# A change to a kernel

A Trainium2 kernel in raw Bass. Each change is traced through the code before it is run; then its result is given, and at the end why.

## The inputs

The reference program's inputs, by name, type and shape:

~~~text
x: float32 [2, 1024, 256]
ctx_512: float32 [2, 77, 128]
g_xattn: float32 [2]
g_ffn: float32 [2]
L0_xattn_Wq: float32 [256, 256]
L0_xattn_bq: float32 [256]
L0_xattn_Wk: float32 [128, 256]
L0_xattn_bk: float32 [256]
L0_xattn_Wv: float32 [128, 256]
L0_xattn_bv: float32 [256]
L0_ffn_w1: float32 [256, 1024]
L0_ffn_b1: float32 [1024]
L0_ffn_w2: float32 [1024, 256]
L0_ffn_b2: float32 [256]
L1_xattn_Wq: float32 [256, 256]
L1_xattn_bq: float32 [256]
L1_xattn_Wk: float32 [128, 256]
L1_xattn_bk: float32 [256]
L1_xattn_Wv: float32 [128, 256]
L1_xattn_bv: float32 [256]
L1_xattn_Wo: float32 [256, 256]
L1_xattn_bo: float32 [256]
L1_ffn_wg: float32 [256, 8]
L1_ffn_w1: float32 [8, 256, 1024]
L1_ffn_b1: float32 [8, 1024]
L1_ffn_w2: float32 [8, 1024, 256]
L1_ffn_b2: float32 [8, 256]
~~~

## The kernel

This version passes the check below. Parts that the changes do not touch are left out, as marked.

~~~python
from contextlib import ExitStack
import concourse.bass as bass
from concourse import mybir
F32 = mybir.dt.float32
F32R = mybir.dt.float32r
BF16 = mybir.dt.bfloat16
I32 = mybir.dt.int32
U32 = mybir.dt.uint32
ALU = mybir.AluOpType
ACT = mybir.ActivationFunctionType
AX_X = mybir.AxisListType.X
P = 128
# ... lines 13 to 19 left out
ROUNDS = ([(0, c) for c in range(4)] + [(1, c) for c in range(4)]
          + [(2, 0), (2, 1), (2, 2), (3, 0), (2, 3), (3, 1), (3, 2), (3, 3), (3, 4)])
PIECES = [(0, 4), (4, 4), (8, 4), (12, 2), (14, 2)]
APPLY_AT, COLUMNS_AT, TOP_AT = {7: 0, 11: 1, 15: 2}, {1: 0, 4: 1, 8: 2, 12: 3}, {7: 0, 11: 1, 13: 2, 16: 3}
HIGH_AT = [1, 3, 5, 7, 9, 11, 13, 14]
LAG, LAG_B = 3, 4
def bcast(ap, shape):
    return ap.to_broadcast(shape)
def flamingo_gated_two_layers(nc, x, ctx_512, g_xattn, g_ffn,
                              Wq0, bq0, Wk0, bk0, Wv0, bv0, w1_0, b1_0, w2_0, b2_0,
                              Wq1, bq1, Wk1, bk1, Wv1, bv1, Wo1, bo1, wg, w1, b1, w2, b2, out):
    B, S, D = x.shape
    KEYS, CD = ctx_512.shape[1:]
    FF = w1_0.shape[1]
    NE = wg.shape[1]
    TOK = B * S
    NT = TOK // P
    NC = NT // 4
    KD = D // P
    PAIRS = FF // (2 * P)
    HEADS, HD = 16, D // 16
    HH = HEADS // KD
# ... lines 42 to 51 left out
    NS = 8
# ... lines 53 to 58 left out
    with ExitStack() as ctx:
        def sb(name, shape, dt=F32):
            return ctx.enter_context(nc.sbuf_tensor(name, shape, dt))
        def sem(name):
            return ctx.enter_context(nc.semaphore(name))
# ... lines 64 to 67 left out
        xn = sb("xn", [P, 2, 4, D])
        xT_hi = sb("xT_hi", [P, 2, KD, 512], F32R)
        xT_lo = sb("xT_lo", [P, 2, KD, 512], F32R)
# ... lines 71 to 75 left out
        wq_hi = sb("wq_hi", [P, KD, D], F32R)
        wq_lo = sb("wq_lo", [P, KD, D], F32R)
# ... lines 78 to 83 left out
        NBR = 4 + 8 + 8 * NE + 8
        biasT = sb("biasT", [P, NBR])
        ident = sb("ident", [P, P])
# ... lines 87 to 95 left out
        nmaxC = sb("nmaxC", [P, 2, HEADS])
# ... lines 97 to 106 left out
        PS = ctx.enter_context(nc.psum_tensor("PS", [P, 8, 512], F32))
        BK0, BQ0, B1_0, B1 = 0, 2, 4, 12
        BQ1, BK1, BV1, BO1 = [B1 + 8 * NE + 2 * i for i in range(4)]
# ... lines 110 to 156 left out
        eC = view(0, 2, HEADS, KEYS)
        eT = view(2464, 2 * KJ, P)
        qT = view(4096, KD, 512)
# ... lines 160 to 164 left out
        Kpar = kv[:, 0:8 * KEYS].rearrange("p (m b h k) -> p m b h k", m=KD, b=2, h=2)
# ... lines 166 to 193 left out
        places = small_take(P).bitcast(BF16).rearrange("p (n j) -> p n j", j=2)
# ... lines 195 to 218 left out
        T = PS[:, 0:2, :]
        H = PS[:, 2:6, :].rearrange("p (s f) n -> p s f n", s=2)
        O = PS[:, 6:8, :].rearrange("p b (t d) -> p (b t) d", d=D)
# ... lines 222 to 234 stand in the diff
        b0_loaded = sem("b0_loaded")
        v0_loaded = sem("v0_loaded")
# ... lines 237 to 269 left out
        xn_ready = sem("xn_ready")
        xn_saved = [sem(f"xn_saved{s}") for s in range(2)]
        tr_ready = sem("tr_ready")
        minus_ready = sem("minus_ready")
        rest_ready = sem("rest_ready")
        xhi_ready = sem("xhi_ready")
        xlo_ready = sem("xlo_ready")
# ... lines 277 to 298 left out
        q_ready = sem("q_ready")
        q_copied = sem("q_copied")
        c_scores = sem("c_scores")
        c_max = sem("c_max")
        c_shift = sem("c_shift")
# ... lines 304 to 307 left out
        c_copB = sem("c_copB")
# ... lines 309 to 311 left out
        c_ctcopied = sem("c_ctcopied")
        c_wo = sem("c_wo")
        c_wofree = sem("c_wofree")
# ... lines 315 to 341 left out
        def round_of(stage, c):
            return ROUNDS.index((stage, c))
        NR = len(ROUNDS)
# ... lines 345 to 351 left out
        def x_ready(eng, stage, c):
            if stage == 0:
                eng.wait_ge(x_loaded[c], 16)
            elif stage == 1:
                eng.wait_ge(x1_ready, 4 * (c + 1))
            elif stage == 2:
                eng.wait_ge(x2_ready, c + 1)
            else:
                eng.wait_ge(x3_ready, PIECES[c][0] + PIECES[c][1])
        def round_used(eng, r):
            s, c = ROUNDS[r] if r < NR else (4, 0)
            if s == 0:
                eng.wait_ge(a_scores, c + 1)
# ... lines 365 to 378 stand in the diff
            r = NR + (n if e == 0 else e + 1)
            return e, p, first, count, r
# ... lines 381 to 387 left out
        PLACES = [(j, h) for j in range(KJ) for h in range(HH) if KEYS * h < min(P * (j + 1), HK) and KEYS * (h + 1) > P * j]
        @block.sync
        def _(sp):
            def later(dst, src):
                sp.dma_start(dst, src).then_inc(setup_loaded, 16)
            def load_x(c):
                sp.dma_start(xr[:, 4 * c:4 * c + 4, :], xf[:, 4 * c:4 * c + 4, :]).then_inc(x_loaded[c], 16)
            def for_v0(dst, src):
                sp.dma_start(dst, src).then_inc(v0_loaded, 16)
            def rows(src):
                return src.rearrange("(r p) -> r p", p=P)
            load_x(0)
            sp.dma_start(wq0_sb, Wq0.rearrange("(k p) e -> p k e", p=P)).then_inc(wq0_loaded, 16)
            load_x(1)
            sp.dma_start(wv1_sb, Wv1).then_inc(v1_loaded, 16)
# ... lines 403 to 428 left out
            def save(d):
                r = round_of(3, d)
                i, n = tiles_of(r)
                sp.wait_ge(x3_ready, i + n)
                sp.dma_start(out_tiles[:, i:i + n, :], xr[:, i:i + n, :]).then_inc(out_init, 16)
                sp.wait_ge(xn_ready, r + 1)
                sp.dma_start(normed_tiles[:, i:i + n, :], xn[:, r % 2, 0:n, :]).then_inc(xn_saved[r % 2], 16)
            load_unit(0)
            load_unit(1)
            for dst, src in ((wq1_raw, Wq1), (wg_raw[:, :, :], wg)):
                sp.dma_start(dst, src.rearrange("(k p) e -> p k e", p=P)).then_inc(query_loaded, 16)
            for dst, src in ((wo[:, :, 0:D], Wo1.rearrange("(k p) e -> p k e", p=P)),
                             (b2_raw, b2_0.partition_broadcast(33)),
                             (bo_row[0:1, :], bo1.rearrange("(r p) -> r p", r=1))):
                sp.dma_start(dst, src).then_inc(late_loaded, 16)
            def place_values(j, h):
                a, b = max(KEYS * h, P * j), min(KEYS * (h + 1), P * (j + 1))
                heads = slice(HD * h, HD * h + HD)
# ... lines 447 to 451 left out
            sp.wait_ge(v1_copied, 1)
            sp.wait_ge(vblk_zeroed, 1)
# ... lines 454 to 458 left out
            load_unit(2 * PAIRS + 1)
            load_unit(2 * PAIRS + 2)
# ... lines 461 to 467 stand in the diff
            save(4)
            for u in range(3 * PAIRS, (NE + 1) * PAIRS):
                load_unit(u)
        @block.gpsimd
        def _(pool):
            def link(ins, n=[0]):
                n[0] += 1
                ins.then_inc(pool_chain, 1)
                pool.wait_ge(pool_chain, n[0])
# ... lines 477 to 484 left out
            pool.affine_select(out=headmask, in_=headmask, compare_op=ALU.is_ge, fill=0.0,
                               base=HD - 1, pattern=[[HD, HH]], channel_multiplier=-1).then_inc(consts_made, 1)
# ... lines 487 to 514 left out
            pool.tensor_tensor(pick_row, bcast(ident[:, 0:8].unsqueeze(2), [P, 8, P]),
                               bcast(ident[:, 32:40].unsqueeze(2), [P, 8, P]), ALU.add).then_inc(pick_ready, 1)
            power(0)
            power(1)
            pool.wait_ge(xn_ready, 2)
# ... lines 520 to 534 left out
            pool.iota(tile_of, pattern=[[0, 2], [1, NT]], base=0, channel_multiplier=0, **flag).then_inc(rt_consts, 1)
            pool.iota(places, pattern=[[1, P], [0, 2]], base=0, channel_multiplier=0, **flag).then_inc(rt_consts, 1)
            pool.iota(part1, pattern=[[1, 1]], base=1, channel_multiplier=1, **flag).then_inc(rt_consts, 1)
# ... lines 538 to 544 stand in the diff
            low_beside(1, 4)
            power(round_of(2, 2))
            low_beside(2, 6)
            power(round_of(3, 0))
            low_beside(3, 8)
            power(round_of(2, 3))
            low_beside(4, 10)
            power(round_of(3, 1))
# ... lines 553 to 558 left out
            def gather(i):
# ... lines 560 to 563 left out
                pool.wait_ge(tr_ready, turns_to(NR + i - 2))
# ... lines 565 to 570 left out
            def scatter(e):
# ... lines 572 to 575 left out
                for j in range(4):
                    a = 4 * e + j
                    pool.wait_ge(y_ready, a + 1)
                    pool.indirect_dma_start(out_rows,
                                            bass.IndirectOffsetOnAxis(ap=dst_idx[:, a:a + 1].bitcast(U32), axis=0),
                                            yD[:, e % 2, j, :], None, bounds_check=TOK - 1, oob_is_err=False,
                                            compute_op=ALU.add).then_inc(added, 16)
# ... lines 583 to 590 left out
        def _(act):
            def link(ins, n=[0]):
                n[0] += 1
                ins.then_inc(act_chain, 1)
                act.wait_ge(act_chain, n[0])
            def x_hi(r):
                act.wait_ge(tr_ready, turns_to(r))
                if r >= 2:
# ... lines 599 to 604 stand in the diff
            def x_copy(r):
                act.wait_ge(tr_ready, r + 1)
                if r >= 2:
                    round_used(act, r - 2)
                act.activation((xT_even, xT_odd)[r % 2], T, ACT.Copy).then_inc(xlo_ready, 1)
            def high_parts(u):
# ... lines 611 to 616 left out
                act.activation(w_hi[:, u % RING, :, :, :].rearrange("p a b c -> p (a b c)"),
                               w_raw[:, u % 2, :, :, :].rearrange("p a b c -> p (a b c)"),
                               ACT.Copy).then_inc(w_hi_ready, 1)
# ... lines 620 to 624 left out
            act.activation(ctxT, PS[:, 2, 0:2 * KEYS].rearrange("p (b k) -> p b k", b=2), ACT.Copy).then_inc(ctx_copied, 1)
            act.wait_ge(setup_psum, 2)
            act.activation(biasT[:, 0:4], PS[:, 4, 320:324], ACT.Copy).then_inc(ctx_copied, 1)
            act.wait_ge(ctx_copied, 2)
            for m in range(KD):
                ins = act.activation(KT0[:, m, :], PS[:, 4, m * 2 * KEYS:(m + 1) * 2 * KEYS], ACT.Identity,
                                     bias=biasT[:, BK0 + m:BK0 + m + 1])
            ins.then_inc(kt_copied, 1)
            act.wait_ge(setup_psum, 3)
            act.activation(wqT, PS[:, 3, :].rearrange("p (k d) -> p k d", k=KD), ACT.Copy).then_inc(wqT_copied, 1)
# ... lines 635 to 637 left out
            act.activation(bq_hl, PS[0:33, 5, 0:2 * KEYS].rearrange("p (b k) -> p b k", b=2), ACT.Copy).then_inc(kw_copied, 1)
# ... lines 639 to 657 left out
            def second_keys():
# ... lines 659 to 665 left out
                for m in range(KD):
                    for h in range(2):
                        act.activation(Kpar[:, m, :, h, :], PS[:, 5, m * 2 * KEYS:(m + 1) * 2 * KEYS]
                                       .rearrange("p (b k) -> p b k", b=2), ACT.Identity, scale=par[:, h:h + 1],
                                       bias=parbk[:, h, m:m + 1]).then_inc(keys_placed, 1)
            for c in range(NC):
# ... lines 672 to 680 left out
                act.activation(eAT[0:KEYS, :], ATA[c % 2][0:KEYS, :], ACT.Copy).then_inc(a_trcopied, 1)
# ... lines 682 to 684 left out
            def apply(r):
                act.wait_ge(shift_ready, 1 if r < 2 * NC else 2)
                act.wait_ge(tr_ready, turns_to(r - 2))
# ... lines 688 to 690 left out
                for i in range(4):
                    ins = act.activation(xn[:, r % 2, i, :], xr[:, 4 * c + i, :], ACT.Identity,
                                         bias=shift_by[:, r % 4, i:i + 1], scale=rstd[:, r % NS, i:i + 1])
                ins.then_inc(xn_ready, 1)
            def apply_last():
# ... lines 696 to 698 left out
                act.wait_ge(tr_ready, turns_to(r - 2))
                act.wait_ge(xn_saved[r % 2], 16 * saves_before(r))
                for i in range(n):
                    ins = act.activation(xn[:, r % 2, i, :], xr[:, first + i, :], ACT.Identity,
                                         bias=shift_by[:, r % 4, i:i + 1], scale=rstd[:, r % NS, i:i + 1])
                ins.then_inc(xn_ready, 1)
            def to_grid(g):
# ... lines 706 to 708 left out
                act.activation(aB[:, g % 2, :, :], H[:, g % 2, :, :], ACT.Identity,
                               bias=small[:, 18:19]).then_inc(grid_ready, 1)
            def ffn_output(c):
# ... lines 712 to 722 stand in the diff
                r = NC + g // PAIRS + 1
                if g < NB_PAIRS:
# ... lines 725 to 729 left out
                    act.activation(g0B[:, g % 2, :, :], kB[:, g % 2, :, :], ACT.Gelu,
                                   bias=small[:, 16:17]).then_inc(gelu_ready, 1)
                    act.activation(kB[:, g % 2, :, :], kB[:, g % 2, :, :], ACT.Gelu,
                                   bias=small[:, 17:18]).then_inc(gelu_ready, 1)
                    if g + 1 < NB_PAIRS:
                        to_grid(g + 1)
                    if g == PAIRS - 1:
                        act.wait_ge(bo_psum, 1)
                        act.activation(bo_bc[:, :], T[:, 0, 0:D + NE], ACT.Copy).then_inc(bo_ready, 1)
                        act.activation(woT, T[:, 1, :], ACT.Copy).then_inc(woT_copied, 1)
                    if g == PAIRS + 2:
                        act.wait_ge(wp_psum, 1)
                        act.activation(wo[:, :, D:D + NE], T[:, 0, 0:KD * NE].rearrange("p (k e) -> p k e", k=KD),
                                       ACT.Copy, scale=tg[:, 1:2]).then_inc(wp_ready, 1)
                    if g == 2 * PAIRS + 2:
# ... lines 745 to 751 stand in the diff
                    if k >= 4:
                        act.wait_ge(hT_used, k - 3)
                    act.activation(hT_hi[:, k % 4, :, :], hB[:, k % 2, :, :].bitcast(I32), ACT.Copy,
# ... lines 755 to 757 left out
                if g < NB_PAIRS:
                    if g % PAIRS == 0:
                        x_hi(r)
# ... lines 761 to 764 left out
            def copy_logits(c):
                act.wait_ge(lgT_ready, c + 1)
                if c >= 1:
                    act.wait_ge(lg_ready, c)
                act.activation(lgT[0:NE, :], T[0:NE, 0, :], ACT.Copy).then_inc(lgT_copied, 1)
            for t in range(NT + 2):
                if 1 <= t <= NT:
# ... lines 772 to 775 left out
                    act.activation(eT[:, 0:4, :], AT0.rearrange("p (j n) -> p j n", j=4),
                                   ACT.Copy).then_inc(c_copA, 1)
                    act.wait_ge(c_trB, s + 1)
                    act.activation(eT[:, 4:8, :], AT1.rearrange("p (j n) -> p j n", j=4),
                                   ACT.Copy).then_inc(c_copB, 1)
                    act.wait_ge(c_trA, 2 * s + 2)
                    n = HK - (KJ - 1) * P
# ... lines 783 to 804 stand in the diff
                        act.wait_ge(hT_used, NB_PAIRS)
                    if t in HIGH_AT:
# ... lines 807 to 810 left out
            act.activation(sel_tok[:, 0, :, :, :], onehotA, ACT.Copy, scale=part1).then_inc(rt_sel, 1)
# ... lines 812 to 814 left out
            for G in range(NG):
# ... lines 816 to 819 left out
                for f in range(2):
                    col = B1 + 8 * e + 2 * p + f
                    act.activation(gD[:, G % 2, f, 0:P * n], H[:, G % 2, f, 0:P * n], ACT.Gelu,
                                   bias=biasT[:, col:col + 1]).then_inc(e_gelu, 1)
# ... lines 824 to 829 left out
        def _(dve):
# ... lines 831 to 835 left out
            def link(ins):
                dve.wait_ge(dve_chain, mark(ins))
# ... lines 838 to 845 left out
            def variances(r, ins):
# ... lines 847 to 853 left out
                dve.tensor_scalar(ve[:, r % NS, 0:n], mv[:, r % NS, 0:n, 1], LN_EPS, None,
                                  ALU.add).then_inc(var_ready, 1)
# ... lines 856 to 859 left out
            def apply(r):
                dve.wait_ge(rstd_ready, r + 1)
                if r >= 2:
                    dve.wait_ge(tr_ready, turns_to(r - 2))
# ... lines 864 to 866 left out
                for i in range(n):
                    ins = dve.tensor_scalar(xn[:, r % 2, i, :], xr[:, first + i, :],
                                            mv[:, r % NS, i, 0:1], rstd[:, r % NS, i:i + 1],
                                            ALU.subtract, ALU.mult)
                ins.then_inc(xn_ready, 1)
            def x_lo(r):
# ... lines 873 to 878 stand in the diff
            link(dve.memset(small[:, 18:19], GRID8))
            link(dve.memset(bias_hl.bitcast(F32), 0.0))
# ... lines 881 to 883 left out
            dve.tensor_reduce(par, headmask.rearrange("p (s h) -> p h s", h=2), AX_X, ALU.add).then_inc(par_ready, 1)
            dve.tensor_copy(Vblk[:, :, :, P:P + HH], bcast(rowmask.unsqueeze(2), [P, KJ, 4, HH]))
# ... lines 886 to 891 left out
            dve.tensor_tensor(bq_hl[32:33], PS[32:33, 5, 0:2 * KEYS].rearrange("p (b k) -> p b k", b=2),
                              bq_hl[32:33].bitcast(F32),
                              ALU.subtract).then_inc(bq_ready, 1)
            apply(1)
            stats(2)
            def split_first_bias():
# ... lines 898 to 900 left out
                dve.tensor_tensor(bias_hl[32:40, :], b1_rows[32:40, :], bias_hi[32:40, :].bitcast(F32),
                                  ALU.subtract).then_inc(bias_split, 1)
            def split_queries():
                dve.wait_ge(query_loaded, 32)
                link(dve.tensor_copy(wq_hi[:, :, :], wq1_raw))
                dve.tensor_tensor(wq_lo[:, :, :], wq1_raw, wq_hi[:, :, :].bitcast(F32),
                                  ALU.subtract).then_inc(late_split, 1)
            def centre_gate():
                dve.wait_ge(bo_ready, 1)
                dve.scalar_tensor_tensor(out=wg_raw[:, :, :],
                                         in0=bcast(bo_bc[:, D:D + NE].unsqueeze(1), [P, KD, NE]), scalar=-1.0 / D,
                                         in1=wg_raw[:, :, :], op0=ALU.mult, op1=ALU.add).then_inc(wg_ready, 1)
                dve.tensor_scalar(bo_unit[:, :], biasT[:, BO1:BO1 + KD], tg[:, 1:2], None, ALU.mult).then_inc(wg_ready, 1)
# ... lines 914 to 927 left out
            def shifts(r, n):
                dve.wait_ge(rstd_ready, r + n)
                here = slice(r % 4, r % 4 + n)
# ... lines 931 to 974 left out
            def interpolate(g):
                k = kB[:, g % 2, :, :]
                dve.wait_ge(gelu_ready, 2 * (g + 1))
                dve.tensor_tensor(k, k, g0B[:, g % 2, :, :], ALU.subtract).then_inc(rise_ready, 1)
# ... lines 979 to 982 left out
            def quantise(g):
# ... lines 984 to 986 left out
                dve.scalar_tensor_tensor(out=hB[:, g % 2, :, :].bitcast(I32), in0=g0B[:, g % 2, :, :], scalar=256.0,
                                         in1=kB[:, g % 2, :, :], op0=ALU.mult, op1=ALU.add).then_inc(quant_ready, 1)
            def low_half(g):
# ... lines 990 to 992 left out
                dve.scalar_tensor_tensor(out=hT_lo[:, g % 4, :, :], in0=hB[:, g % 2, :, :].bitcast(I32),
                                         scalar=2.0 ** -8, in1=hT_hi[:, g % 4, :, :].bitcast(F32),
                                         op0=ALU.mult, op1=ALU.subtract).then_inc(hlo_ready, 1)
            def ffn_residual(c):
                dve.wait_ge(o_free, c + 1)
                dve.scalar_tensor_tensor(out=xr[:, 4 * c:4 * c + 4, :], in0=xn[:, (c + 1) % 2, :, :].bitcast(I32),
                                         scalar=tg_unit,
# ... lines 1000 to 1021 stand in the diff
                    segment(g)
                    if g % PAIRS == PAIRS - 1 and g > PAIRS:
# ... lines 1024 to 1063 left out
            def heads_logits(s):
                dve.wait_ge(lg_copied, s // 4 + 1)
                dve.tensor_tensor(logits[:, s, :], yC[:, s % 2, D:D + NE], logits[:, s, :], ALU.add).then_inc(lg_added, 1)
            def rows_logits(c):
                r = round_of(2, c)
                here = slice(4 * c, 4 * c + 4)
# ... lines 1070 to 1073 left out
            def top_two(c):
                first, n = PIECES[c]
                here = slice(first, first + n)
# ... lines 1077 to 1086 left out
                for k in range(2):
                    ins = dve.tensor_tensor(mask_bf[:, :, k, here].rearrange("p e t -> p t e"),
                                            bcast(ixf[:, k, here].unsqueeze(2), [P, n, NE]),
                                            bcast(iota_e.unsqueeze(1), [P, n, NE]), ALU.is_equal)
                return ins
            for t in range(NT + 2):
# ... lines 1093 to 1095 left out
                if t == 2:
                    ffn_residual(NC - 1)
                if t < NT:
# ... lines 1099 to 1105 stand in the diff
                    apply(round_of(3, 3))
                if 1 <= t <= NT:
                    normalise(t - 1)
# ... lines 1109 to 1121 left out
                if t == NT - 1:
                    stats(round_of(3, 3))
                if t in COLUMNS_AT:
                    rows_logits(COLUMNS_AT[t])
                if 3 <= t < 15:
                    r = round_of(3, (t - 3) // 4)
                    ins = row_stats(r, (t - 3) % 4)
                    if t % 4 == 2:
# ... lines 1130 to 1135 stand in the diff
            dve.wait_ge(x3_ready, first + 1)
            dve.bn_stats(st[:, r4 % 2, 0, :], xr[:, first, :])
# ... lines 1138 to 1153 left out
            dve.tensor_scalar(ve[:, r4 % NS, 0:n], mv[:, r4 % NS, 0:n, 1], LN_EPS, None, ALU.add).then_inc(var_ready, 1)
# ... lines 1155 to 1167 left out
            def rows_hot(part):
                here = slice(4 * part, 4 * part + 4)
# ... lines 1170 to 1257 left out
            for G in range(NG + LAG):
                if G < NG:
# ... lines 1260 to 1264 left out
                    if G == 6:
# ... lines 1266 to 1268 left out
                        dve.tensor_tensor(slot_gate[:, :], slot_gate[:, :], slot_sums[:, 0:32], ALU.add).then_inc(gates_read, 1)
# ... lines 1270 to 1275 left out
        def _(pe):
            def split_mm(o, lhs, rhs, start, stop, skip=False):
                (lh, ll), (rh, rl) = lhs, rhs
                pe.matmul(o, lh, rh, start=start, stop=False, skip_group_check=skip)
                pe.matmul(o, lh, rl, start=False, stop=False, skip_group_check=skip)
                return pe.matmul(o, ll, rh, start=False, stop=stop, skip_group_check=skip)
            def transpose_x(r):
                if r < NR:
                    pe.wait_ge(xn_ready, r + 1)
                T_free()
                turned[0] += 1
                for i in range(tiles_of(r)[1]):
                    if r >= NR:
                        e = r - NR
                        pe.wait_ge(gathered[e % 2][i], 16 * sum(1 for q in range(e % 2, e + 1, 2) if INPUTS[q][2] > i))
                    for k in range(KD):
                        o, i_n = T[:, k, P * i:P * i + P], xn[:, r % 2, i, P * k:P * k + P]
                        if NC < r <= 2 * NC:
                            ins = pe.matmul(o, i_n, ident[:, :], start=(i == 0), stop=False, is_transpose=True,
                                            skip_group_check=True)
                        else:
                            ins = pe.transpose(o, i_n, ident[:, :])
# ... lines 1298 to 1303 stand in the diff
            def T_free():
# ... lines 1305 to 1311 stand in the diff
                    pe.wait_ge(lg_copied, logit_rows[0])
            def keep_warm(bank, n):
                for _ in range(n):
                    pe.matmul(PS[:, bank, :].rearrange("p (a b) -> p a b", a=4), ones_bf[:, :],
                              bcast(ones_bf[:, :].unsqueeze(1), [P, 4, P]), start=True, stop=True)
# ... lines 1317 to 1466 left out
            def project(g, only=None):
# ... lines 1468 to 1481 left out
                for i in range(tile, tile + count) if only is None else [only]:
                    for f in range(2):
# ... lines 1484 to 1488 left out
                        ins = split_mm(O_last[:, 0, :] if alone and i == 3 else O[:, i, :], h, w, first, last, skip=True)
                    if i == 2 and g == NB_PAIRS + NG - 1:
# ... lines 1491 to 1519 stand in the diff
                pe.wait_ge(minus_ready, 1)
                for k in range(KD):
                    ins = pe.matmul(T[:, k, :], minus_ident, xT_hi[:, r % 2, k, :], start=False, stop=True,
                                    skip_group_check=True)
                ins.then_inc(rest_ready, 1)
# ... lines 1525 to 1537 stand in the diff
                        attend_values(NC - 1)
                    if g == PAIRS - 1:
                        output_bias()
# ... lines 1541 to 1562 left out
            def logits_columns(c):
# ... lines 1564 to 1566 left out
                for k in range(KD):
                    ins = split_mm(T[0:NE, 0, :], (wg_hi[:, k, :], wg_lo[:, k, :]), xT(r, k), k == 0, k == KD - 1)
                ins.then_inc(lgT_ready, 1)
                logit_chunks[0] += 1
            def logits_rows(c):
                pe.wait_ge(lgT_copied, c + 1)
                for i in range(4):
                    ins = pe.transpose(LG[:, i, :], lgT[0:NE, P * i:P * i + P], ident[0:NE, 0:NE])
                ins.then_inc(lg_ready, 1)
# ... lines 1576 to 1584 stand in the diff
            def turn(s, q, dst):
                m, j = divmod(ORDER[q], KJ)
                n = min(P, HK - j * P)
                e = eC[:, s % 2, :, :].rearrange("p h k -> p (h k)")
                return pe.transpose(dst[0:n, :], e[:, m * HK + j * P:m * HK + j * P + n], ident[:, :])
            for t in range(1, NT + 2):
                c = t // 4
                s = t - 1
                if 1 <= t <= NT:
# ... lines 1594 to 1606 stand in the diff
                        pe.wait_ge(o_free, NC)
                    if s >= 2:
                        pe.wait_ge(c_wofree, s - 1)
# ... lines 1610 to 1628 stand in the diff
                    b = s // (NT // 2)
                    if s >= 1:
                        pe.wait_ge(c_conc, s)
# ... lines 1632 to 1634 left out
                    for q, jj in enumerate(ORDER):
                        if q == 4:
# ... lines 1637 to 1651 stand in the diff
                    for k in range(KD):
# ... lines 1653 to 1658 stand in the diff
            pe.wait_ge(rt_rank, 1)
            pe.wait_ge(consts_made, 7)
            marks = mask_bf[:, :, :, :].rearrange("p e k t -> p (e k t)")
            shifted = marks.rearrange("p (e s) -> p e s", e=NE)[:, :, 0:2 * NT - 1]
            pe.matmul(PS[:, 5, 0:256], ones_bf[:, :], marks, start=True, stop=False)
            pe.matmul(PS[:, 5, 0:256], tri[:, :], marks, start=False, stop=False)
            pe.matmul(PS[:, 5, 0:256].rearrange("p (e s) -> p e s", e=NE)[:, :, 1:2 * NT], tri_up[:, :], shifted,
# ... lines 1666 to 1705 left out
def kernel(**inputs):
# ... lines 1707 to 1711 left out
    for name in _INS:
        a = np.ascontiguousarray(inputs[name])
        arrays[f"in_{name}"] = a
        args.append(nc.dram_tensor(f"in_{name}", a.shape, mybir.dt.from_np(a.dtype), kind="ExternalInput").ap())
# ... lines 1716 to 1719 left out
~~~

## The check

Each version is built for the chip and then run in the instruction-level simulator with its race detector on. The run must end, and the outputs must be finite and agree with the reference within bounds. A version can fail by a data race, a semaphore race, a deadlock, NaN or inf, wrong values, a read of memory that it has not written, or a refusal by the build. The simulator fills memory that was never written with NaN and refuses most reads of bytes that still belong to an earlier tile.

## Change 1, to the kernel above

~~~diff
--- before.py
+++ after.py
@@ -222,13 +222,14 @@
         SA_pad = [PS[:, 2 + 2 * i, 0:4 * KP].rearrange("p (t n) -> p t n", t=4) for i in range(2)]
         SA = [s[:, :, 0:KEYS] for s in SA_pad]
         ATA = [PS[:, 3 + 2 * i, :] for i in range(2)]
-        SC = PS[:, 2:5, :]
+        TQ = PS[:, 0, :]
+        SC = PS[:, 1:5, :]
         AT0, AT1, PV = PS[:, 5, :], PS[:, 6, :], PS[:, 7, 0:2 * (P + HH)]
         O_last = PS[:, 1:2, 0:D]
         slot_sums = PS[:, 7, 0:96]
-        LG = PS[:, 1, 0:4 * NE].rearrange("p (t e) -> p t e", t=4)
-        def score_set(i):
-            return [pair for pair in (i, 3 + i, 6 + i) if pair < HEADS // 2]
+        LG = TQ[:, 0:4 * NE].rearrange("p (t e) -> p t e", t=4)
+        def scored(m):
+            return SC[:, :, 2 * KEYS * m:2 * KEYS * m + 2 * KEYS].rearrange("p b (h k) -> p b h k", h=2)
         x_loaded = [sem(f"x_loaded{c}") for c in range(NC)]
         ctx_loaded = sem("ctx_loaded")
         wq0_loaded = sem("wq0_loaded")
@@ -365,14 +366,20 @@
             elif s == 1:
                 eng.wait_ge(hid_ready, PAIRS * (c + 1))
             elif s == 2:
-                eng.wait_ge(q_ready, c + 1)
+                eng.wait_ge(q_ready, KD * (c + 1))
                 eng.wait_ge(lgT_ready, c + 1)
             elif s == 3:
                 eng.wait_ge(lgT_ready, NC)
             else:
                 eng.wait_ge(hid_ready, NB_PAIRS + PAIRS * (r - NR + 1))
         def turns_to(r):
-            return sum(1 for q in range(r + 1) if q >= NR or ROUNDS[q][0] != 3)
+            return sum(halves_of(q) for q in range(r + 1))
+        def halves_of(r):
+            if r >= NR or ROUNDS[r][0] < 2 or ROUNDS[r] == (2, 0):
+                return 1
+            return 2 if ROUNDS[r][0] == 2 else 0
+        def half_turned(half):
+            return TQ.rearrange("p (k n) -> p k n", k=KD), slice(256 * half, 256 * half + 256)
         def step_of(G):
             n, p = divmod(G, PAIRS)
             e, first, count = BLOCKS[n]
@@ -461,7 +468,7 @@
             save(1)
             load_unit(2 * PAIRS + 3)
             save(2)
-            sp.wait_ge(c_scores, 3 * NT)
+            sp.wait_ge(c_scores, NT)
             sp.dma_start(b2e_bc, b2.rearrange("e d -> (e d)").partition_broadcast(P)
                          .rearrange("p (e d) -> p e d", e=NE)).then_inc(b2e_loaded, 16)
             save(3)
@@ -538,7 +545,7 @@
             link(pool.memset(notfirst, 1.0))
             pool.memset(notfirst[:, :, 0:1], 0.0).then_inc(rt_consts, 1)
             def low_beside(i, t):
-                pool.wait_ge(c_max, t + 1)
+                pool.wait_ge(c_max, KD * t + 1)
                 low_parts(PAIRS + i)
             power(round_of(2, 1))
             low_beside(0, 2)
@@ -599,6 +606,12 @@
                     round_used(act, r - 2)
                 n = P * tiles_of(r)[1]
                 act.activation(xT_hi[:, r % 2, :, 0:n], T[:, :, 0:n], ACT.Copy).then_inc(xhi_ready, 1)
+            def x_hi_half(r, half):
+                act.wait_ge(tr_ready, turns_to(r) - 1 + half)
+                if half == 0:
+                    round_used(act, r - 2)
+                turned, columns = half_turned(half)
+                act.activation(xT_hi[:, r % 2, :, columns], turned, ACT.Copy).then_inc(xhi_ready, 1)
             def x_rest(r):
                 act.wait_ge(rest_ready, r - NC)
                 act.activation(xT_lo[:, r % 2, :, :], T, ACT.Copy).then_inc(xlo_ready, 1)
@@ -712,11 +725,10 @@
                 act.wait_ge(hT_used, PAIRS * (c + 1))
                 act.wait_ge(tr_ready, NC + c + 2)
                 act.activation(xn[:, (c + 1) % 2, :, :].bitcast(I32), O, ACT.Copy, scale=256.0).then_inc(o_free, 1)
-            def copy_queries(c):
-                act.wait_ge(q_ready, c + 1)
-                for m in range(KD):
-                    act.activation(qT[:, m, :], T[:, m, :], ACT.Identity,
-                                   bias=biasT[:, BQ1 + m:BQ1 + m + 1]).then_inc(q_copied, 1)
+            def copy_queries(c, m):
+                act.wait_ge(q_ready, KD * c + m + 1)
+                act.activation(qT[:, m, :], T[:, m, :] if c == 0 else TQ, ACT.Identity,
+                               bias=biasT[:, BQ1 + m:BQ1 + m + 1]).then_inc(q_copied, 1)
             act.activation(minus_ident, ident[:, :], ACT.Copy, scale=-1.0).then_inc(minus_ready, 1)
             to_grid(0)
             for g in range(NB_PAIRS + 1):
@@ -745,7 +757,8 @@
                         act.wait_ge(wp_psum, 2)
                         act.activation(bo_bc[:, D:D + NE], T[:, 0, 0:NE], ACT.Copy).then_inc(wp_ready, 1)
                 if g == NB_PAIRS:
-                    copy_queries(0)
+                    for m in range(KD):
+                        copy_queries(0, m)
                 if g >= 1:
                     k = g - 1
                     act.wait_ge(quant_ready, k + 1)
@@ -783,22 +796,23 @@
                     act.activation(eT[0:n, 8:10, :], AT0[0:n, 0:2 * P].rearrange("p (j n) -> p j n", j=2),
                                    ACT.Copy).then_inc(c_copA, 1)
                 c = t // 4
-                if t % 4 == 2 and c + 1 < NC:
-                    x_hi(round_of(2, c + 1))
-                if t % 4 == 3 and c + 1 < NC:
-                    copy_queries(c + 1)
-                if t in COLUMNS_AT:
-                    copy_logits(COLUMNS_AT[t])
                 if t >= 2:
                     s = t - 2
                     act.wait_ge(c_ctr, s + 1)
                     act.activation(concT[:, s % 2, :, :], AT0[:, 256:512].rearrange("p (k n) -> p k n", k=2),
                                    ACT.Copy).then_inc(c_ctcopied, 1)
                 if t < NT:
-                    for i, heads in enumerate((slice(0, 12), slice(12, 16))):
-                        act.wait_ge(c_shift, 2 * t + 1 + i)
+                    for m in range(KD):
+                        heads = slice(HH * m, HH * m + HH)
+                        act.wait_ge(c_shift, KD * t + m + 1)
                         act.activation(eC[:, t % 2, heads, :], eC[:, t % 2, heads, :], ACT.Exp, scale=HD ** -0.5
                                        ).then_inc(c_exp, 1)
+                        if t % 4 == 2 and c + 1 < NC:
+                            x_hi_half(round_of(2, c + 1), m)
+                        if t % 4 == 3 and c + 1 < NC:
+                            copy_queries(c + 1, m)
+                        if m == 0 and t in COLUMNS_AT:
+                            copy_logits(COLUMNS_AT[t])
                     if t == 0:
                         ffn_output(NC - 1)
                     if t == 1:
@@ -873,6 +887,11 @@
                 dve.wait_ge(xhi_ready, turns_to(r) - NC)
                 n = P * tiles_of(r)[1]
                 dve.tensor_tensor(xT_lo[:, r % 2, :, 0:n], T[:, :, 0:n], xT_hi[:, r % 2, :, 0:n].bitcast(F32),
+                                  ALU.subtract).then_inc(xlo_ready, 1)
+            def x_lo_half(r, half):
+                dve.wait_ge(xhi_ready, turns_to(r) - NC - 1 + half)
+                turned, columns = half_turned(half)
+                dve.tensor_tensor(xT_lo[:, r % 2, :, columns], turned, xT_hi[:, r % 2, :, columns].bitcast(F32),
                                   ALU.subtract).then_inc(xlo_ready, 1)
             link(dve.memset(small[:, 16:17], -GRID8))
             link(dve.memset(small[:, 17:18], STEP - GRID8))
@@ -1000,22 +1019,18 @@
                                          in1=xr[:, 4 * c:4 * c + 4, :], op0=ALU.mult,
                                          op1=ALU.add).then_inc(x2_ready, 1)
             def shift(t):
-                dve.wait_ge(c_scores, 3 * t + 2)
                 if t >= 2:
                     dve.wait_ge(c_trA, 2 * (t - 1))
                     dve.wait_ge(c_trB, t - 1)
-                big = SC[:, 0:2, 0:6 * KEYS].rearrange("p b (h k) -> p b h k", k=KEYS)
-                rest = SC[:, 2, 0:4 * KEYS].rearrange("p (h k) -> p h k", k=KEYS)
-                mx = nmaxC[:, t % 2, :]
-                dve.tensor_reduce(mx[:, 12:16], rest, AX_X, ALU.max, negate=True).then_inc(c_max, 1)
-                dve.wait_ge(c_scores, 3 * t + 3)
-                link(dve.tensor_reduce(mx[:, 0:12].rearrange("p (b h) -> p b h", b=2), big, AX_X, ALU.max,
-                                       negate=True))
-                dve.tensor_tensor(eC[:, t % 2, 0:12, :].rearrange("p (b h) k -> p b h k", b=2), big,
-                                  bcast(mx[:, 0:12].rearrange("p (b h) -> p b h", b=2).unsqueeze(3),
-                                        [P, 2, 6, KEYS]), ALU.add).then_inc(c_shift, 1)
-                dve.tensor_tensor(eC[:, t % 2, 12:16, :], rest, bcast(mx[:, 12:16].unsqueeze(2), [P, 4, KEYS]),
-                                  ALU.add).then_inc(c_shift, 1)
+                dve.wait_ge(c_scores, t + 1)
+                for m in range(KD):
+                    mx = nmaxC[:, t % 2, HH * m:HH * m + HH]
+                    dve.tensor_reduce(mx.rearrange("p (b h) -> p b h", h=2), scored(m), AX_X, ALU.max, negate=True
+                                      ).then_inc(c_max, 1)
+                    dve.wait_ge(c_max, KD * t + m + 1)
+                    dve.tensor_tensor(eC[:, t % 2, HH * m:HH * m + HH, :].rearrange("p (b h) k -> p b h k", h=2), scored(m),
+                                      bcast(mx.rearrange("p (b h) -> p b h", h=2).unsqueeze(3), [P, HH // 2, 2, KEYS]),
+                                      ALU.add).then_inc(c_shift, 1)
             for g in range(NB_PAIRS + LAG):
                 r = NC + g // PAIRS + 1
                 if g < NB_PAIRS:
@@ -1099,7 +1114,7 @@
                     if t % 4 == 1 and c + 1 < NC:
                         apply(round_of(2, c + 1))
                     if t % 4 == 2 and c + 1 < NC:
-                        x_lo(round_of(2, c + 1))
+                        x_lo_half(round_of(2, c + 1), 0)
                     if t in APPLY_AT:
                         apply(round_of(3, APPLY_AT[t]))
                 if t == NT:
@@ -1130,6 +1145,8 @@
                         variances(r, ins)
                 if t in TOP_AT:
                     link(top_two(TOP_AT[t]))
+                if t % 4 == 2 and c + 1 < NC:
+                    x_lo_half(round_of(2, c + 1), 1)
             r4 = round_of(3, 4)
             first, n = tiles_of(r4)
             dve.wait_ge(rstd_ready, r4 - NS + 1)
@@ -1298,6 +1315,15 @@
                     if r == NR and i < 1:
                         keep_warm(3, 3)
                 ins.then_inc(tr_ready, 1)
+            def transpose_half(r, half):
+                pe.wait_ge(xn_ready, r + 1)
+                T_free()
+                turned[0] += 1
+                o = half_turned(half)[0]
+                for i in range(2):
+                    for k in range(KD):
+                        ins = pe.transpose(o[:, k, P * i:P * i + P], xn[:, r % 2, 2 * half + i, P * k:P * k + P], ident[:, :])
+                ins.then_inc(tr_ready, 1)
             def xT(r, k, a=0, n=512):
                 return xT_hi[:, r % 2, k, a:a + n], xT_lo[:, r % 2, k, a:a + n]
             turned, queries, logit_chunks, logit_rows = [0], [0], [0], [0]
@@ -1305,7 +1331,7 @@
                 if turned[0]:
                     pe.wait_ge(xlo_ready, turned[0])
                 if queries[0]:
-                    pe.wait_ge(q_copied, KD * queries[0])
+                    pe.wait_ge(q_copied, queries[0])
                 if logit_chunks[0]:
                     pe.wait_ge(lgT_copied, logit_chunks[0])
                 if logit_rows[0]:
@@ -1491,29 +1517,25 @@
                         ins.then_inc(half_done, 1)
                 if only != 2:
                     ins.then_inc(hT_used, 1)
-            def queries_of(c):
+            def queries_of(c, m):
                 pe.wait_ge(xlo_ready, turns_to(round_of(2, c)))
-                T_free()
-                for m in range(KD):
-                    for k in range(KD):
-                        w = [a[:, k, P * m:P * m + P] for a in (wq_hi, wq_lo)]
-                        ins = split_mm(T[:, m, :], w, xT(round_of(2, c), k), k == 0, k == KD - 1)
+                if c > 0 or m == 0:
+                    T_free()
+                for k in range(KD):
+                    w = [a[:, k, P * m:P * m + P] for a in (wq_hi, wq_lo)]
+                    ins = split_mm(T[:, m, :] if c == 0 else TQ, w, xT(round_of(2, c), k), k == 0, k == KD - 1)
                 ins.then_inc(q_ready, 1)
                 queries[0] += 1
-            def scores(t, i):
+            def scores(t):
                 b = t // (NT // 2)
                 here = slice(P * (t % 4), P * (t % 4) + P)
-                places = []
-                if i >= 1:
-                    pe.wait_ge(c_scores, 3 * t + i)
-                for pair in score_set(i):
-                    m, strip = divmod(pair, 4)
-                    rows = slice(32 * strip, 32 * strip + 32)
-                    bank, slot = divmod(pair, 3)
-                    o = SC[:, bank, 2 * KEYS * slot:2 * KEYS * slot + 2 * KEYS]
-                    places.append((o.rearrange("p (h k) -> p h k", h=2), rows, m))
-                for o, rows, m in places:
-                    ins = pe.matmul(o, qT[rows, m, here], Kpar[rows, m, b, :, :], start=True, stop=True)
+                pe.wait_ge(q_copied, KD * (t // 4 + 1))
+                pe.wait_ge(c_shift, KD * t)
+                for m in range(KD):
+                    for strip in range(4):
+                        rows = slice(32 * strip, 32 * strip + 32)
+                        ins = pe.matmul(SC[:, strip, 2 * KEYS * m:2 * KEYS * m + 2 * KEYS].rearrange("p (h k) -> p h k", h=2),
+                                        qT[rows, m, here], Kpar[rows, m, b, :, :], start=True, stop=True)
                 ins.then_inc(c_scores, 1)
             def subtract_halves(r):
                 pe.wait_ge(xhi_ready, r - NC + 1)
@@ -1525,13 +1547,12 @@
             for g in range(NB_PAIRS + LAG_B):
                 if g == NB_PAIRS:
                     pe.wait_ge(late_split, 1)
-                    queries_of(0)
+                    for m in range(KD):
+                        queries_of(0, m)
                 if g == NB_PAIRS + 2:
                     pe.wait_ge(keys_placed, 4)
-                    pe.wait_ge(q_copied, KD)
                     pe.wait_ge(grid_ready, NB_PAIRS)
-                    for i in range(3):
-                        scores(0, i)
+                    scores(0)
                 if g < NB_PAIRS:
                     hidden(g)
                     if g == 0:
@@ -1576,9 +1597,6 @@
                 logit_rows[0] += 1
             def turn_heads(s):
                 pe.wait_ge(c_conc, s + 1)
-                pe.wait_ge(c_copB, min(s + 2, NT))
-                if s >= 1:
-                    pe.wait_ge(c_wofree, s)
                 for k in range(KD):
                     ins = pe.transpose(AT0[:, D + P * k:D + P * k + P], conc[:, s % 2, P * k:P * k + P], ident[:, :])
                 ins.then_inc(c_ctr, 1)
@@ -1594,13 +1612,13 @@
                     pe.wait_ge(c_exp, 2 * s + 1)
                     if s >= 1:
                         pe.wait_ge(c_copA, 2 * s)
+                    if s >= 2:
+                        pe.wait_ge(c_ctcopied, s - 1)
                     for q in range(4):
                         ins = turn(s, q, AT0[:, P * q:P * q + P])
                     ins.then_inc(c_trA, 1)
                 if t < NT:
-                    pe.wait_ge(q_copied, KD * (c + 1))
-                    pe.wait_ge(c_shift, 2 * t)
-                    scores(t, 0)
+                    scores(t)
                 if 1 <= t <= NT:
                     pe.wait_ge(c_exp, 2 * s + 2)
                     if s == 0:
@@ -1610,19 +1628,19 @@
                     for q in range(4):
                         ins = turn(s, 4 + q, AT1[:, P * q:P * q + P])
                     ins.then_inc(c_trB, 1)
-                if t < NT:
-                    scores(t, 1)
-                if 1 <= t <= NT:
                     pe.wait_ge(c_copA, 2 * s + 1)
+                    if t >= 2:
+                        turn_heads(t - 2)
                     for q in range(2):
                         ins = turn(s, 8 + q, AT0[:, P * q:P * q + P])
                     ins.then_inc(c_trA, 1)
-                if t < NT:
-                    scores(t, 2)
-                    if t % 4 == 2 and c + 1 < NC:
-                        transpose_x(round_of(2, c + 1))
-                    if t % 4 == 3 and c + 1 < NC:
-                        queries_of(c + 1)
+                if t > NT:
+                    turn_heads(t - 2)
+                if t < NT and c + 1 < NC:
+                    if t % 4 == 2:
+                        transpose_half(round_of(2, c + 1), 0)
+                    if t % 4 == 3:
+                        queries_of(c + 1, 0)
                 if t in COLUMNS_AT:
                     logits_columns(COLUMNS_AT[t])
                 if 1 <= t <= NT:
@@ -1637,15 +1655,13 @@
                             pe.wait_ge(c_copB, s + 1)
                         if q == 8:
                             pe.wait_ge(c_copA, 2 * s + 2)
-                            if t >= 2:
-                                turn_heads(t - 2)
                         m, j = divmod(jj, KJ)
                         n = min(P, HK - j * P)
                         ins = pe.matmul(pv[:, m, :], eT[0:n, q, :], Vblk[0:n, j, 2 * b + m, :],
                                         start=(q == 0), stop=(q == 2 * KJ - 1), skip_group_check=True)
                     ins.then_inc(c_pv, 1)
-                if t > NT:
-                    turn_heads(t - 2)
+                if t % 4 == 3 and c + 1 < NC:
+                    queries_of(c + 1, 1)
                 if t >= 2:
                     s = t - 2
                     pe.wait_ge(c_ctcopied, s + 1)
@@ -1653,6 +1669,8 @@
                         ins = pe.matmul(AT1[:, 0:D + NE], concT[:, s % 2, k, :], wo[:, k, :],
                                         start=(k == 0), stop=(k == KD - 1))
                     ins.then_inc(c_wo, 1)
+                if t % 4 == 2 and c + 1 < NC:
+                    transpose_half(round_of(2, c + 1), 1)
                 if t in COLUMNS_AT:
                     logits_rows(COLUMNS_AT[t])
             keep_warm(5, 5)
~~~

### Trace

1. Hunks in order.
   - Views: new `TQ` is bank 0, `SC` becomes banks 1-4 (was 2-4), `LG` moves from bank 1 to bank 0, and `scored(m)` replaces `score_set`.
   - `round_used` and `turns_to`: `q_ready` now counts KD per chunk, and rounds (2,1), (2,2), (2,3) count two turns each.
   - SP: the `c_scores` wait becomes NT. Pool: the `c_max` wait becomes `KD * t + 1`.
   - ACT: `x_hi_half`, `copy_queries(c, m)`, and a reordered `t` loop with exp over 8 heads per m.
   - DVE: `x_lo_half` and a new `shift`.
   - PE: `transpose_half`, `T_free`, `queries_of(c, m)` and `scores(t)`. `turn_heads` loses its waits on `c_copB` and `c_wofree`. The loop order changes, and a `c_ctcopied` wait goes before the first AT0 turns.

2. Turn counts. Indices 0-8 give `turns_to(8)` = 9; then `turns_to(9)` = 11, `turns_to(10)` = 13, `turns_to(12)` = 15. `x_lo_half(9, 0)` waits `xhi_ready` ≥ 11-4-1 = 6; round 8 left 5, so the first half makes 6 and the second 7. `turned[0]` rises once per half and each half adds one `xlo_ready`. The counts agree.

3. Score shapes. D = 256 gives KD = 2 and HH = 8. The pair at (strip, m) sits in bank 1+strip at column 2·KEYS·m, and holds heads 8m+2·strip+h. `scored(m)` is [P,4,2,KEYS], `mx` is viewed as [P,4,2], and the `eC` slice as [P,4,2,KEYS]. The head order matches `Kpar`. Could row tiles meet in one bank? The PSUM page of the Trainium skill says two different row tiles may not write the same bank at once. Strips 0-3 write four different banks, and the two m of one strip share one row tile. Nothing meets.

4. Bank 1 is new to scores. `scores(0)` follows `wait_ge(q_copied, KD*1)`, so ACT has read T banks 0 and 1. Banks 2-4 are covered by `grid_ready, NB_PAIRS`. Later scores wait `c_shift` ≥ 2t, meaning both DVE reads of the previous set are done.

5. Does `copy_queries(c+1, m)` overwrite `qT` while it is still in use? At t = 3 ACT has first waited `c_shift` ≥ 2·3+m+1. DVE raised that after `c_scores` ≥ 4, so `scores(3)` has finished reading. `scores(4)` waits `q_copied` ≥ 4, which both m copies supply.

6. Bank 0 now serves turns, queries, lgT and LG. Columns run at t = 1, 4, 8, 12, halves at t%4 = 2, and queries at t%4 = 3. Rows wait `lgT_copied`, and the next user passes `T_free`, which waits `lg_copied`. At t = 2 the second half waits `xlo_ready` from DVE's `x_lo_half(r, 0)`, which precedes `normalise` in the DVE loop, and ACT's first `x_hi_half` needs only the first turn and old rounds. No printed cycle forms.

7. Exp slices. The first four turns wait `c_exp` ≥ 2s+1, which now covers heads 0-7 instead of 0-11. `ORDER` itself is left out. The `eT[0:n, 8:10]` copy puts the partial tiles last, consistent with the first four being m = 0; no fault is shown.

8. AT0 (bank 5). At t, PE waits `c_copA` ≥ 2s+1, then `turn_heads(t-2)` writes columns 256-511 and the last turns write 0-255. Does ACT's `concT` read meet those last turns? ACT waits `c_trA` ≥ 2s+2 for its preceding copy, so PE is past them. The next first turns wait `c_ctcopied` ≥ s-1, which at step t+1 is t-1, the copy just described. Bank 5 holds.

9. AT1 (bank 6) and the dropped waits. The old `turn_heads(s)` held `pe.wait_ge(c_copB, min(s + 2, NT))` and `pe.wait_ge(c_wofree, s)`. The output matmul writes `AT1[:, 0:D + NE]` at the end of each t ≥ 2.
   - Middle trip, t = 8: before the AT1 turns, `if s >= 2: pe.wait_ge(c_wofree, s - 1)` with s = 7 asks 6. Output matmuls at t = 2..7 are six, so all have been read. The copies out of AT1 are covered by `c_copB` ≥ 8 at q == 4.
   - So for t ≤ NT the removed waits are duplicated.

10. Last trip, t = NT+1 = 17 (16 tiles, as the `PIECES` cover). The `1 <= t <= NT` block is skipped, and with it the remaining `c_wofree` wait. PE runs `turn_heads(15)`, whose only wait is now `c_conc` ≥ 16, then `pe.wait_ge(c_ctcopied, 16)`, then the matmul into AT1. The previous occupant of AT1 is the output of tile 14, written at t = 16 and counted as `c_wo` = 15. Its release is `c_wofree` = 15, exactly what the removed line asked with s = 15.

11. Is that release implied elsewhere? `c_ctcopied` 16 comes from ACT, which at t = 17 waits only `c_ctr` ≥ 16. That comes from `turn_heads(15)`, which needs `c_conc` 16. `c_conc` 16 is the result of `normalise(15)`, run by DVE at t = 16 and fed by `c_pv` 16, which PE signals before it issues the tile-14 output matmul. DVE's reading of AT1 is in lines 1109-1121 or nearby, left out, but must wait `c_wo`, and the printed loop places `normalise(t - 1)` ahead of that region. Adding the row `bo_bc` to the output, with one value per column, suits a DVE tensor op rather than ACT's per-partition bias. So `c_conc` 16 precedes DVE's read of tile 14.

12. Could another wait at t = 17 close it? `logits_columns`, `transpose_half` and `queries_of` do not run there, so `T_free` is not reached. `c_copB` and `c_copA` speak of ACT copies only. Program order on PE says nothing about DVE's read. The chain `c_conc` → `c_ctr` → `c_ctcopied` → output matmul runs beside DVE's read of the same columns of bank 6, with no edge between them. The PSUM page also makes a TensorE write beside a VectorE read of one bank × quadrant an error rather than a stall.

13. Remaining places. Pool's `c_max` ≥ 2t+1 and SP's `c_scores` ≥ NT match the new increments, and `nmaxC` reuse is behind `c_scores`, which is behind `c_shift`. Nothing more appears.

14. Weighing. Counts, shapes and the moved banks hold. The one fault met is the lost `c_wofree` wait on the tail trip: the last output matmul may overwrite AT1 while tile 14's result is being read. This is a missing order that a race detector would be expected to report whatever the timing, ahead of any wrong value. The residual doubt is the left-out AT1 reader. The forecast is a data race on PSUM bank 6.

Verdict before the run: it fails with a data race (chance of passing: 14 in 100).

### Result

The version failed with a data race.

~~~text
PsumBankConflict: PSUM bank conflict (core 0): PE WRITE(PS) and the earlier DVE READ(PS) both use PSUM bank 6, partitions 0-31, and nothing orders them: the earlier instruction is DVE instruction #529 and engine PE is only synchronized with DVE instructions through #528.
Prior Instruction I-2505 : DVE TensorTensor wait:S[c_wo]>=15 out=[dt.float32@tmp_set+7104:[[8192, 128], [1, 264]]] in=[dt.float32@PS_set+3072:[[4096, 128], [1, 264]], dt.float32@bo_bc_set:[[264, 128], [1, 264]]] op=AluOpType.add  update:S[c_wofree]++1
Current Instruction I-4867 :  PE Matmult wait:S[c_ctcopied]>=16 out=[dt.float32@PS_set+3072:[[4096, 128], [1, 264]]] in=[dt.float32@wo_set:[[528, 128], [1, 264]], dt.float32@tmp_set+6848:[[8192, 128], [1, 128]]] start_tensor_calc=True stop_tensor_calc=False tile_size=(128, 128) tile_position=(0, 0) 
~~~

## Trying a fix

Step 10 found this. DVE #529, waiting `c_wo` ≥ 15, reads tile 14 from bank 6 and raises `c_wofree`; PE's I-4867, waiting `c_ctcopied` ≥ 16, overwrites those columns. The tail needs `c_wofree` ≥ 15 only; earlier trips and `c_copB` remain covered.

~~~diff
--- before.py
+++ after.py
@@ -1636,4 +1636,5 @@
                     ins.then_inc(c_trA, 1)
                 if t > NT:
+                    pe.wait_ge(c_wofree, t - 2)
                     turn_heads(t - 2)
                 if t < NT and c + 1 < NC:
~~~

At t = 17 the new wait asks for 15, the increment carried by DVE #529, before PE writes AT1 again. That read's own wait is `c_wo` ≥ 15, already issued at t = 16, and the old `turn_heads(15)` held the same wait, so a new deadlock is unlikely. The remaining doubt is a second fault in the expert phase, after this point, where the changed turn counts and banks meet left-out lines. Chance of passing: 84 in 100.

The patched version passed the check.

The run confirms the missing release, and it reached the expert phase without the second fault that the forecast feared; nothing was run on a chip. The patch cures the race but orders slightly more than needed: its wait also holds `turn_heads(15)`, whose turns write bank 5, behind DVE's read. After `pe.wait_ge(c_ctcopied, s + 1)` it would hold the output matmul and what follows it, but not `turn_heads(15)`.

## Why change 1 failed

The deciding rule, from the PSUM page of the Trainium skill and the simulator's message, is that two engines may not touch one bank and quadrant unordered. Before the change, `if s >= 1: pe.wait_ge(c_wofree, s)` in `turn_heads` protected the last trip. On a chip nothing holds PE behind this read; an overlap raises `PSUM_COLLISION` and mostly gives wrong read data, and a write ahead of the read replaces the values. How often they overlap was not measured.

The trace in hindsight. Steps 10 to 12 decided it, and they hold. Step 11 rested on left-out lines: it guessed that a DVE add with `bo_bc` reads AT1, after `normalise(15)`. The message confirms the add and its wait, and its last synchronized DVE instruction, the one just ahead of the add, fits that order without naming it. Step 7 left `ORDER` unseen; the patched version's pass, with one wait added, supports the new exp split in the simulator. The same pass supports the counts of step 2 and the order of step 6 there.

To carry over. When a wait is removed because another wait in the loop repeats it, check the trips, such as the drain, in which the block holding that other wait is skipped, and ask which wait still frees the memory written there.
